# A change to a kernel

A Trainium2 kernel in Tile for eight cores. Each change is traced through the code before it is run; then its result is given, and at the end why.

## The inputs

From the reference program:

~~~python
kernel_name = 'mk_adj_resnorm_d1_adj_r2_8ebe4a'
_drawn_inputs = setup_float32
def setup_float32(seed: int=0):
    np.random.seed(seed)
    _w = jnp.asarray
    def _rec_inputs():
        import jax
        import jax.numpy as jnp
        _gk = jax.random.key(0)
        x = -0.003407 + 1.001 * jax.random.normal(jax.random.fold_in(_gk, 1), (32, 256, 128), jnp.float32)
        _a = jax.random.bernoulli(jax.random.fold_in(_gk, 2), 0.0078125, (32, 256, 256))
        _a = jnp.logical_or(_a, jnp.swapaxes(_a, -1, -2))
        _a = jnp.logical_or(_a, jnp.eye(256, dtype=bool))
        _af = _a.astype(jnp.float32)
        _af = _af * jax.random.uniform(jax.random.fold_in(_gk, 3), (32, 256, 256), jnp.float32, 0.05, 0.999994)
        adj = _af
        return (x, adj)
    x, adj = _rec_inputs()
    def _L0_gnn_setup():
        import jax, jax.numpy as jnp
        import numpy as np
        LN_EPS = 1e-05
        def _layernorm(x, gamma, beta):
            mu = jnp.mean(x, axis=-1, keepdims=True)
            var = jnp.mean(jnp.square(x - mu), axis=-1, keepdims=True)
            return (x - mu) * jax.lax.rsqrt(var + LN_EPS) * gamma + beta
        key = jax.random.key(0)
        ks = jax.random.split(key, 10)
        B, N, D, O = (2, 256, 128, 128)
        node_features = jax.random.normal(ks[0], (B, N, D), dtype=jnp.float32)
        adjacency = jax.random.uniform(ks[1], (B, N, N), dtype=jnp.float32)
        s1 = 1.0 / np.sqrt(2 * D)
        s2 = 1.0 / np.sqrt(D + O)
        W1 = jax.random.uniform(ks[2], (2 * D, O), jnp.float32, -s1, s1)
        b1 = jax.random.uniform(ks[3], (O,), jnp.float32, -s1, s1)
        g1 = jnp.ones((O,), jnp.float32)
        be1 = jnp.zeros((O,), jnp.float32)
        W2 = jax.random.uniform(ks[4], (D + O, O), jnp.float32, -s2, s2)
        b2 = jax.random.uniform(ks[5], (O,), jnp.float32, -s2, s2)
        g2 = jnp.ones((O,), jnp.float32)
        be2 = jnp.zeros((O,), jnp.float32)
        return {'node_features': node_features, 'adjacency': adjacency, 'W1': W1, 'b1': b1, 'g1': g1, 'be1': be1, 'W2': W2, 'b2': b2, 'g2': g2, 'be2': be2}
    _L0_gnn_all = _L0_gnn_setup()
    _L0_gnn_in = {k: v for k, v in _L0_gnn_all.items() if k in ('W1', 'b1', 'g1', 'be1', 'W2', 'b2', 'g2', 'be2')}
    del _L0_gnn_all
    return {'x': x, 'adj': adj, 'L0_gnn_W1': _L0_gnn_in['W1'], 'L0_gnn_b1': _L0_gnn_in['b1'], 'L0_gnn_g1': _L0_gnn_in['g1'], 'L0_gnn_be1': _L0_gnn_in['be1'], 'L0_gnn_W2': _L0_gnn_in['W2'], 'L0_gnn_b2': _L0_gnn_in['b2'], 'L0_gnn_g2': _L0_gnn_in['g2'], 'L0_gnn_be2': _L0_gnn_in['be2']}
def setup_float32(seed=0):
    import zlib
    import numpy as np
    out = dict(_drawn_inputs(seed))
    spreads = {'L0_gnn_g1': (1.0, 0.2),
     'L0_gnn_be1': (0.0, 0.1),
     'L0_gnn_g2': (1.0, 0.2),
     'L0_gnn_be2': (0.0, 0.1)}
    factors = {}
    for name, (base, spread) in spreads.items():
        noise = np.random.default_rng([zlib.crc32(name.encode()), seed]).standard_normal(out[name].shape)
        drawn = base * np.exp(spread * noise) if base else spread * noise
        out[name] = jnp.asarray(drawn.astype(out[name].dtype))
    for name, factor in factors.items():
        out[name] = (out[name] * factor).astype(out[name].dtype)
    return out
def setup_inputs():
    return {k: jnp.asarray(v).astype(jnp.bfloat16) for k, v in setup_float32(0).items()}
~~~

## The kernel

This version passes the check below. Lines that stand in the diff are not repeated here, as marked.

~~~python
import ml_dtypes
import numpy as np
import concourse.bass as bass
import concourse.tile as tile
from concourse import mybir
F32 = mybir.dt.float32
BF16 = mybir.dt.bfloat16
F16 = mybir.dt.float16
I32 = mybir.dt.int32
U16 = mybir.dt.uint16
ALU = mybir.AluOpType
ACTF = mybir.ActivationFunctionType
AX = mybir.AxisListType
NG = 4
# ... lines 15 to 22 stand in the diff
    ax = ("core_a", "core_b", "hbm")
    return {"x": (ax, None, None), "adj": (ax, None, None)}
def _bcast(ap, n):
    return ap[None, :].broadcast_to([n, ap.shape[0]])
def kernel(tc: tile.TileContext, ins: dict, outs: list) -> None:
# ... lines 28 to 39 stand in the diff
    with (
        tc.sbuf_pool(name="const", bufs=1) as cp,
        tc.sbuf_pool(name="work", bufs=2) as wp,
        tc.psum_pool(name="ps", bufs=1) as pp,
# ... lines 44 to 82 stand in the diff
        nc.gpsimd.memset(brow[:], 0.0)
        mhalf = cp.tile([128, 2], F32, name="mhalf")
        nc.gpsimd.memset(mhalf[:], -0.5)
        quarter = cp.tile([128, 1], BF16, name="quarter")
        nc.gpsimd.memset(quarter[:], 0.25 / 128)
        onesb = cp.tile([128, 256], BF16, name="onesb")
        nc.vector.memset(onesb[:], 1.0)
        rank_e = cp.tile([128, OC], F32, name="rank_e")
# ... lines 91 to 109 stand in the diff
                for t in range(2):
                    nc.tensor.transpose(pat[:, jc, t * 128 : (t + 1) * 128], ad[:, t, jc::2], identb)
            mT = wp.tile([128, 2, 256], BF16, name=f"mT{tag}", bufs=bufs)
            nc.vector.tensor_scalar(mT[:], pat[:].bitcast(U16), 0.0, None, op0=ALU.not_equal)
            if cnt is not None:
                for t in range(2):
                    for jc in range(2):
                        cnt(t, jc, mT[:, jc, t * 128 : (t + 1) * 128])
            return mT
        def ranks(mT, bufs, tag, bank="ga"):
            pX = pp.tile([128, 2, 256], F32, name=bank, bufs=3)
            for t in range(2):
                for jc in range(2):
                    nc.tensor.matmul(pX[:, t], mT[:, jc, t * 128 : (t + 1) * 128], U[:, jc], start=(t == 0 and jc == 0), stop=(t == 1 and jc == 1))
            X = wp.tile([128, 2, 256], F32, name=f"X{tag}", bufs=bufs)
            nc.scalar.activation(X[:], pX[:], ACTF.Relu, scale=65536.0)
            Xh = X[:].rearrange("p t j -> p (t j)").bitcast(BF16).rearrange("p (t j b) -> p t j b", t=2, b=2)[:, :, :, 1]
            pXT = pp.tile([128, 2, 256], BF16, name=bank, bufs=3)
            for jc in range(2):
                for t in range(2):
                    nc.tensor.transpose(pXT[:, jc, t * 128 : (t + 1) * 128], Xh[:, t, jc::2], identb)
            XT = wp.tile([128, 2, 256], BF16, name=f"XT{tag}", bufs=bufs)
            nc.vector.tensor_copy(XT[:], pXT[:])
# ... lines 133 to 140 stand in the diff
                nc.tensor.matmul(
                    pcnt[:, g, t : t + 1], mT, onesb[:, 0:1], start=(g == 0 and t == 0 and jc == 0), stop=(g == NG - 1 and t == 1 and jc == 1)
                )
            return cnt
        MT = []
        def neg_mean(w, n, name):
            m = cp.tile([128, 2], F32, name=f"{name}_m")
            nc.vector.reduce_sum(m[0:n], w, axis=AX.X)
            nc.vector.tensor_scalar(m[0:n], m[0:n], -1.0 / 128, None, op0=ALU.mult)
            return m
        m1 = neg_mean(w1[:], 128, "w1")
        w1c = cp.tile([128, 2, 128], BF16, name="w1c")
        m1b = cp.tile([128, 1], F32, name="m1b")
        nc.vector.tensor_scalar(m1b[:], m1[:, 1:2], 2.0, None, op0=ALU.mult)
        nc.scalar.activation(w1c[:, 0], w1[:, 0], ACTF.Identity, bias=m1[:, 0:1])
        nc.scalar.activation(w1c[:, 1], w1[:, 1], ACTF.Identity, bias=m1b[:], scale=2.0)
        w1cg = cp.tile([128, 2, 128], BF16, name="w1cg")
        for h in range(2):
            nc.vector.scalar_tensor_tensor(w1cg[:, h], w1[:, h], m1[:, h : h + 1], vec["g1"][:], op0=ALU.add, op1=ALU.mult)
        def centred_row(out_c, out_g, k, gk, p):
            sm = cp.tile([64, 1], F32, name=f"{k}_s")
            nc.vector.reduce_sum(sm[p : p + 1], vec[k][p : p + 1], axis=AX.X)
            m = cp.tile([64, 1], F32, name=f"{k}_m")
            nc.vector.tensor_scalar(m[p : p + 1], sm[p : p + 1], -1.0 / 128, None, op0=ALU.mult)
# ... lines 165 to 175 stand in the diff
                nc.tensor.transpose(pxt[:, t * 128 : (t + 1) * 128], xg[:, t], identb)
            xt = wp.tile([128, 256], BF16, name=f"xt{tag}", bufs=bufs)
            nc.scalar.copy(xt[:], pxt[:])
            pmt = pp.tile([128, 2, 256], F32, name="ga", bufs=3)
            nc.tensor.matmul(pmt[:, 0], w1c[:, 0], xt[:], start=True, stop=False)
            nc.tensor.matmul(pmt[:, 1], w1c[:, 1], xt[:], start=False, stop=True)
            mt = wp.tile([128, 2, 256], BF16, name="mt")
            nc.scalar.copy(mt[:, 0].rearrange("o (p t) -> o t p", t=2), pmt[:, 0].rearrange("o (t p) -> o t p", t=2))
            nc.scalar.activation(mt[:, 1], pmt[:, 1], ACTF.Identity, bias=b1c2[:])
            sq = wp.tile([128, 2, 256], BF16, name="sq")
            nc.vector.tensor_tensor(sq[:], mt[:], mt[:], op=ALU.mult)
            psq = pp.tile([128, 2], F32, name="ga", bufs=3)
            for t in range(2):
                nc.tensor.matmul(psq[:, t : t + 1], sq[:, 1, t * 128 : (t + 1) * 128], quarter[:], start=(t == 0), stop=(t == 1))
            sqi = wp.tile([128, 2], F32, name="sqi")
            nc.scalar.copy(sqi[:], psq[:])
            pvar = pp.tile([128, 2, 256], F32, name="ga", bufs=3)
            for t in range(2):
                ts = slice(t * 128, (t + 1) * 128)
                nc.tensor.matmul(pvar[:, t], mt[:, 1, ts], mt[:, 0], start=(t == 0), stop=False)
                nc.tensor.matmul(pvar[:, t], onesb[:, 0:128], sq[:, 0], start=False, stop=(t == 1))
            var = wp.tile([128, 2, 256], BF16, name=f"var{tag}", bufs=bufs)
            for t in range(2):
# ... lines 199 to 214 stand in the diff
                nc.vector.tensor_scalar(S[:, k], XT, float((255 - k) * 65536), None, op0=ALU.is_equal)
            return S
        def top8(k1, k2, tag):
            kv = wp.tile([128, 2, 2, 8], F32, name=f"kv{tag}")
            for q, kk in ((0, k1), (1, k2)):
                for t in range(2):
                    nc.vector.max(out=kv[:, q, t], in_=kk[:, t])
            return kv
        def decode(kv, tag):
            kvi = wp.tile([128, 2, 2, 8], I32, name=f"kvi{tag}")
# ... lines 225 to 243 stand in the diff
            D = wp.tile([128, 2 * ns, 128], BF16, name=f"D{tag}", bufs=bufs)
            for t in range(2):
                nc.vector.tensor_tensor(
                    D[:, t * ns : (t + 1) * ns].rearrange("p k (a b) -> p k a b", b=2),
                    idt.rearrange("p (a b) -> p a b", b=2)[:, None].broadcast_to([128, ns, 64, 2]),
                    wb[:, t, 0:ns, None, :].broadcast_to([128, ns, 64, 2]),
                    op=ALU.mult,
                )
            return D
        def std_rows(std, tag, bufs):
# ... lines 254 to 260 stand in the diff
            for h in range(0, ns, 4):
                w = min(4, ns - h)
                c0 = t * ns + h
                pz = pp.tile([128, 4, 128], F32, name="pz", bufs=3)
                nc.tensor.matmul(pz[:, 0:w], identb, mr[:, t, 1][:, None, :].broadcast_to([128, w, 128]), start=True, stop=False)
                for kk in range(w):
                    for jc in range(2):
                        nc.tensor.matmul(pz[:, kk], S[:, h + kk, jc, ts], mr[:, jc, 0], start=False, stop=False)
                nc.tensor.matmul(pz[:, 0:w], stdt[:], be1blk[:, c0 : c0 + w, :], start=False, stop=True)
                msg = wp.tile([128, 4, 128], BF16, name=f"msg{tag}", bufs=4)
                for kk in range(w):
                    nc.scalar.activation(msg[:, kk], pz[:, kk], ACTF.Gelu, scale=rstd[:, c0 + kk : c0 + kk + 1])
                for kk in range(w):
                    k = h + kk
                    nc.tensor.matmul(pagg, msg[:, kk], D[:, c0 + kk], start=(start and k == 0), stop=(stop and last is None and k == ns - 1))
            if last is not None:
                nc.tensor.matmul(pagg, last[0], last[1][:, ts], start=False, stop=stop)
        G = [None] * NG
# ... lines 279 to 295 stand in the diff
        nc.tensor.matmul(poff[:, 0], upper, ov[:], start=True, stop=False)
        nc.tensor.matmul(poff[:, 0, :, 1], onesb[:, 0:128], ov[:, :, 0], start=False, stop=False)
        nc.tensor.matmul(poff[:, 1], onesb[:, 0:128], ov[:], start=False, stop=True)
        tot = cp.tile([128, NG], F32, name="tot")
        nc.vector.reduce_sum(tot[:], poff[:, 1], axis=AX.X)
        fl = cp.tile([128, 1], F32, name="fl")
        nc.vector.reduce_max(fl[:], tot[:], axis=AX.X)
        flag = cp.tile([128, 1], I32, name="flag")
        nc.vector.tensor_scalar(flag[:], fl[:], float(OC), None, op0=ALU.is_gt)
        nf = cp.tile([128, 1], F32, name="nf")
        nc.vector.tensor_scalar(nf[:], fl[:], float(OC), None, op0=ALU.is_le)
        identn = cp.tile([128, 128], BF16, name="identn")
        nc.vector.tensor_scalar(identn[:], identb, nf[:], None, op0=ALU.mult)
        offs = cp.tile([128, NG, 2], F16, name="offs")
        nc.vector.tensor_scalar(offs[:], poff[:, 0], 256.0, None, op0=ALU.min)
        noff = cp.tile([128, NG, 2], BF16, name="noff")
        nc.vector.tensor_scalar(noff[:], offs[:], -65536.0, None, op0=ALU.mult)
        half = cp.tile([128, NG, 2, 2], F16, name="half")
        nc.vector.tensor_scalar(half[:], ov[:, :, :, None].broadcast_to([128, NG, 2, 2]), 0.5, None, op0=ALU.mult)
        mid = cp.tile([128, NG, 2, 2], F16, name="mid")
        nc.vector.scalar_tensor_tensor(
# ... lines 317 to 322 stand in the diff
                aF = wp.tile([128, 2, 256], BF16, name="aF", bufs=1)
                nc.vector.tensor_copy(aF[:], adjs[:, bass.ds(g, 1)].rearrange("p o t j -> p (o t) j"))
# ... lines 325 to 338 stand in the diff
                    kv = top8(k1, k2, "F")
                    for q, kk in ((0, k1), (1, k2)):
                        for t in range(2):
                            nc.vector.match_replace(out=kk[:, t], in_to_replace=kv[:, q, t], in_values=kk[:, t], imm_value=0.0)
# ... lines 343 to 389 stand in the diff
                for t in range(2):
                    nc.tensor.matmul(pov[:, jc], Xh[:, t, jc::2], A[:, 2 * g + t, 0:OC], start=(jc == 0 and t == 0), stop=False)
                    nc.tensor.matmul(pov[:, jc], noff[:, g, t : t + 1].broadcast_to([128, 128]), A[:, 2 * g + t, 0:OC], start=False, stop=False)
            for q, src in ((0, G[g]["var"]), (1, adjs[:, g])):
                for jc in range(2):
                    for t in range(2):
                        nc.tensor.matmul(pov[:, 2 + 2 * q + jc], src[:, t, jc::2], A[:, 2 * g + t, 0:OC], start=False, stop=(q == 1 and jc == 1 and t == 1))
            So = So_all[:, g]
            nc.vector.scalar_tensor_tensor(
                So[:, :, 0:OC], pov[:, 0:2], 1.0 / 65536, rank_e[:, None, :].broadcast_to([128, 2, OC]), op0=ALU.mult, op1=ALU.is_equal
            )
            prod = prod_all[:, g]
            nc.vector.tensor_tensor(
                prod[:, :, 0:OC].rearrange("p (q j) e -> p q j e", q=2),
                pov[:, 2:6].rearrange("p (q j) e -> p q j e", q=2),
                So[:, None, :, 0:OC].broadcast_to([128, 2, 2, OC]),
                op=ALU.mult,
            )
            pw = pp.tile([128, 2], F32, name="pov")
            for q in range(2):
                for jc in range(2):
                    nc.tensor.matmul(pw[:, q : q + 1], prod[:, 2 * q + jc], onesb[:, 0:1], start=(q == 0 and jc == 0), stop=(q == 1 and jc == 1))
            vo = wp.tile([128, 1], F32, name="vo")
            nc.vector.tensor_scalar(vo[:], pw[:, 0:1], EPS, None, op0=ALU.add)
            wo = wp.tile([128, 1], F32, name="wo")
            nc.vector.tensor_scalar(wo[:], pw[:, 1:2], nf[:], None, op0=ALU.mult)
            ro = wp.tile([128, 1], F32, name="ro")
            nc.gpsimd.tensor_tensor(ro[:], vo[:], mhalf[:, 0:1], op=ALU.pow)
            po = pp.tile([128, 128], F32, name="pov")
# ... lines 419 to 426 stand in the diff
            nc.scalar.activation(msgo[:], zo[:], ACTF.Gelu)
            pat = pp.tile([128, 256], BF16, name="pov")
            for t in range(2):
                nc.tensor.transpose(pat[:, t * 128 : (t + 1) * 128], A[:, 2 * g + t], identb)
            WA = wp.tile([128, 256], BF16, name="WA")
            nc.scalar.activation(WA[:], pat[:], ACTF.Copy, scale=wo[:])
            M[g].update(msgo=msgo, WA=WA)
        def msgs(g, ts=(0, 1), bank="pagg"):
            c = M[g]
            mr = G[g]["mr"]
            n = len(ts)
            pagg = pp.tile([128, n, 128], F32, name=bank)
            nc.tensor.matmul(pagg[:].rearrange("p t i -> p (t i)"), identb, aggx[:, g, ts[0] * 128 : (ts[-1] + 1) * 128], start=True, stop=False)
            for t in ts:
                messages(t, KS, c["S"], c["D"], mr, c["stdt"], c["rstd"], pagg[:, t - ts[0]], "M", False, t == ts[-1], last=(c["msgo"][:], c["WA"]))
# ... lines 442 to 453 stand in the diff
            pu = pp.tile([128, n, 256], F32, name="ga", bufs=3)
            ssq = wp.tile([128, n], F32, name=f"ssq{n}")
            junk = wp.tile([128, 128], F32, name="junk")
            s = wp.tile([128, n, 128], F32, name=f"s{n}")
            mv = wp.tile([128, n, 2], F32, name=f"mv{n}")
            osb = cp.tile([128, n, 128], BF16, name=f"osb{g}{ts[0]}")
            for q, t in enumerate(ts):
                nc.tensor.matmul(pu[:, q], xt[:, t * 128 : (t + 1) * 128], w2cg[:, 0].rearrange("p a b -> p (a b)"), start=(q == 0), stop=False)
                nc.tensor.matmul(pu[:, q], onesb[:, 0:128], brow[:].rearrange("p a b -> p (a b)"), start=False, stop=False)
            for q in range(n):
                nc.tensor.matmul(pu[:, q], aggt[:, q], w2cg[:, 1].rearrange("p a b -> p (a b)"), start=False, stop=(q == n - 1))
            for q in range(n):
                nc.scalar.activation(junk[:], pu[:, q, 0:128], ACTF.Square, scale=float(128 ** -0.5), accum_out=ssq[:, q : q + 1])
            r1 = wp.tile([128, n], F32, name=f"r1{n}")
            nc.vector.tensor_scalar(ssq[:], ssq[:], EPS, None, op0=ALU.add)
            nc.gpsimd.tensor_tensor(r1[:], ssq[:], mhalf[:, 0:n], op=ALU.pow)
            st6 = wp.tile([128, n, 6], F32, name=f"st6{n}")
            for q, t in enumerate(ts):
                nc.vector.scalar_tensor_tensor(
                    s[:, q], pu[:, q, 128:256], r1[:, q : q + 1], xbe2[:, g, t], op0=ALU.mult, op1=ALU.add
                )
                nc.vector.bn_stats(st6[:, q], s[:, q])
                nc.vector.bn_aggr(mv[:, q], st6[:, q])
            r3 = wp.tile([128, n], F32, name=f"r3{n}")
            nc.vector.tensor_scalar(r3[:], mv[:, :, 1], EPS, None, op0=ALU.add)
            nc.gpsimd.tensor_tensor(r3[:], r3[:], mhalf[:, 0:n], op=ALU.pow)
            for q in range(n):
                nc.vector.tensor_scalar(osb[:, q], s[:, q], mv[:, q, 0:1], r3[:, q : q + 1], op0=ALU.subtract, op1=ALU.mult)
            q = len(pieces)
            pieces.append((g, ts))
            inc = cc.remote_dma_broadcast_einops(
                every[g][:, :, ts[0] : ts[-1] + 1], osb[:], remote_sem=cc.sems[q], repeat="R p t f -> S p R t f"
# ... lines 486 to 505 stand in the diff
            for q, (g, ts) in enumerate(pieces):
                cc.wait_inc(cc.sems[q], incs[q], acquire=[every[g][:, :, ts[0] : ts[-1] + 1]])
        ovw = out.rearrange("(r g) (p t) d -> g p r (t d)", g=NG, t=2)
        for g in range(NG):
            nc.sync.dma_start(ovw[g], every[g][:].rearrange("p r t d -> p r (t d)"))
~~~

## The check

Each version is built for the chip and then run in the instruction-level simulator with its race detector on. The run must end, and the outputs must be finite and agree with the reference within bounds. A version can fail by a data race, a semaphore race, a deadlock, NaN or inf, wrong values, a read of memory that it has not written, or a refusal by the build. The simulator fills memory that was never written with NaN and refuses most reads of bytes that still belong to an earlier tile. Tile gives a tile its slot at its first write; tiles of one tag take their slots in the order in which the code first writes them, while other ready work may be reordered; a deadlock over slots is found when the kernel is built.

## Change 1, to the kernel above

~~~diff
--- before.py
+++ after.py
@@ -15,8 +15,6 @@
 KS = 8
 OC = 64
 NS = 2 * KS
-NB = NS + 1
-ONE = 32
 EPS = 1e-5
 MAGIC = 0x5F3759DF
 def input_shard_spec():
@@ -28,12 +26,11 @@
     nc = tc.nc
     x, adj = ins["x"], ins["adj"]
     out = outs[0]
-    cb = np.zeros((128, 256 + OC + NB), np.float32)
+    cb = np.zeros((128, 256 + OC + NS), np.float32)
     cb[:, 0:128] = np.eye(128)
     cb[:, 128:256] = np.triu(np.ones((128, 128)), 1)
     cb[:, 256 : 256 + OC] = np.arange(OC)
     cb[0:NS, 256 + OC : 256 + OC + NS] = np.eye(NS)
-    cb[ONE, 256 + OC :] = 1.0
     cbd = nc.inline_tensor(cb.astype(ml_dtypes.bfloat16), name="consts_b")
     u = 255.0 * np.eye(256) - np.triu(np.ones((256, 256)), 1)
     cud = nc.inline_tensor(u.astype(ml_dtypes.bfloat16).reshape(128, 2, 256), name="consts_u")
@@ -44,39 +41,39 @@
     ):
         xs = cp.tile([128, NG, 2, 128], BF16, name="xs")
         adjs = cp.tile([128, NG, 2, 256], BF16, name="adjs")
-        ch = cp.tile([128, 256 + OC + NB], BF16, name="ch")
+        ch = cp.tile([128, 256 + OC + NS], BF16, name="ch")
         U = cp.tile([128, 2, 256], BF16, name="U")
         w1 = cp.tile([128, 2, 128], BF16, name="w1")
         w2 = cp.tile([128, 2, 128], BF16, name="w2")
         vec = {}
-        for k, rows in (("g1", 128), ("b1", 64), ("be1", 128), ("g2", 128), ("be2", 128), ("b2", 1)):
+        for k, rows in (("g1", 128), ("b1", 1), ("be1", 128), ("g2", 128), ("be2", 128), ("b2", 1)):
             vec[k] = cp.tile([rows, 128], BF16, name=f"v_{k}")
-        def load_adj(eng, g):
-            eng.dma_start(adjs[:, g], adj[g].rearrange("(p t) j -> p t j", t=2))
-        def load_vec(eng, k):
-            eng.dma_start(vec[k][:], _bcast(ins[f"L0_gnn_{k}"], vec[k].shape[0]))
         b1col = cp.tile([128, 1], BF16, name="b1col")
-        load_adj(nc.sync, 0)
+        warm = cp.tile([128, 1], F32, name="warm")
+        def load_adj(g):
+            nc.sync.dma_start(adjs[:, g], adj[g].rearrange("(p t) j -> p t j", t=2))
+        def load_vec(k):
+            nc.sync.dma_start(vec[k][:], _bcast(ins[f"L0_gnn_{k}"], vec[k].shape[0]))
+        load_adj(0)
         nc.scalar.dma_start(w1[:], ins["L0_gnn_W1"].rearrange("(t p) o -> p t o", p=128))
         nc.sync.dma_start(ch[:], cbd[:])
         nc.scalar.dma_start(xs[:, 0:2], x[0:2].rearrange("g (p t) d -> p g t d", t=2))
         nc.sync.dma_start(U[:], cud[:])
-        load_vec(nc.scalar, "g1")
-        load_adj(nc.sync, 1)
-        nc.scalar.dma_start(b1col[:], ins["L0_gnn_b1"].rearrange("(p o) -> p o", o=1))
-        load_adj(nc.sync, 2)
-        load_adj(nc.sync, 3)
-        load_vec(nc.gpsimd, "b1")
-        load_vec(nc.gpsimd, "be1")
+        load_vec("be1")
+        load_adj(1)
+        nc.sync.dma_start(b1col[:], ins["L0_gnn_b1"].rearrange("(p o) -> p o", o=1))
+        load_vec("g1")
+        load_adj(2)
+        load_adj(3)
+        load_vec("b1")
         nc.sync.dma_start(xs[:, 2:4], x[2:4].rearrange("g (p t) d -> p g t d", t=2))
         nc.sync.dma_start(w2[:], ins["L0_gnn_W2"].rearrange("(t p) o -> p t o", p=128))
         for k in ("b2", "g2", "be2"):
-            load_vec(nc.sync, k)
+            load_vec(k)
         identb = ch[:, 0:128]
         upper = ch[:, 128:256]
         iota_e = ch[:, 256 : 256 + OC]
         sel = ch[:, 256 + OC :]
-        warm = cp.tile([128, 1], F32, name="warm")
         nc.vector.memset(warm[:], 0.0)
         nc.scalar.activation(warm[:], warm[:], ACTF.Gelu)
         brow = cp.tile([128, 2, 128], BF16, name="brow")
@@ -91,19 +88,24 @@
         nc.vector.tensor_scalar(rank_e[:], iota_e, -1.0, 255.0 - KS, op0=ALU.mult, op1=ALU.add)
         aggx = cp.tile([128, NG, 256], BF16, name="aggx")
         nc.vector.memset(aggx[:], 0.0)
-        rowv = cp.tile([64, 128], BF16, name="rowv")
-        nc.vector.memset(rowv[:], 0.0)
+        b1row = cp.tile([128, 128], BF16, name="b1row")
+        nc.vector.memset(b1row[:], 0.0)
         A = cp.tile([128, 2 * NG, 128], BF16, name="A")
         nc.gpsimd.memset(A[:, :, OC:], 0.0)
         So_all = cp.tile([128, NG, 2, 128], BF16, name="So_all")
         nc.gpsimd.memset(So_all[:, :, :, OC:], 0.0)
         prod_all = cp.tile([128, NG, 4, 128], BF16, name="prod_all")
         nc.gpsimd.memset(prod_all[:, :, :, OC:], 0.0)
-        be1blk = cp.tile([128, NB, 128], BF16, name="be1blk")
+        be1blk = cp.tile([128, NS, 128], BF16, name="be1blk")
         nc.vector.memset(be1blk[:], 0.0)
         stds = cp.tile([128, NG, 128], BF16, name="stds")
         nc.vector.memset(stds[:], 0.0)
-        nc.vector.memset(stds[:, :, ONE : ONE + 1], 1.0)
+        nc.gpsimd.tensor_tensor(
+            be1blk[0:NS],
+            sel[0:NS, :, None].broadcast_to([NS, NS, 128]),
+            vec["be1"][0:NS, None, :].broadcast_to([NS, NS, 128]),
+            op=ALU.mult,
+        )
         def edges(ad, bufs, tag, cnt=None):
             pat = pp.tile([128, 2, 256], BF16, name="pz", bufs=3)
             for jc in range(2):
@@ -133,8 +135,8 @@
             return X, Xh, XT
         def keys(X, bits, bufs, tag):
             k = wp.tile([128, 2, 256], F32, name=tag, bufs=bufs)
-            nc.gpsimd.tensor_tensor(k[:], X[:], bits.bitcast(U16), op=ALU.add)
-            return k
+            i = nc.gpsimd.tensor_tensor(k[:], X[:], bits.bitcast(U16), op=ALU.add)
+            return k, i
         pcnt = pp.tile([128, NG, 2], F32, name="pov")
         def counter(g):
             def cnt(t, jc, mT):
@@ -165,11 +167,12 @@
             if out_c is not None:
                 nc.vector.tensor_scalar(out_c, vec[k][p : p + 1], m[p : p + 1], None, op0=ALU.add)
             nc.vector.scalar_tensor_tensor(out_g, vec[k][p : p + 1], m[p : p + 1], vec[gk][p : p + 1], op0=ALU.add, op1=ALU.mult)
-        pb1 = pp.tile([128, 1], F32, name="ga", bufs=3)
-        nc.tensor.matmul(pb1[:], onesb[:, 0:128], b1col[:], start=True, stop=True)
         b1c2 = cp.tile([128, 1], F32, name="b1c2")
-        nc.vector.scalar_tensor_tensor(b1c2[:], pb1[:], -1.0 / 128, b1col[:], op0=ALU.mult, op1=ALU.add)
-        nc.vector.tensor_scalar(b1c2[:], b1c2[:], 2.0, None, op0=ALU.mult)
+        def bias_col():
+            pb1 = pp.tile([128, 1], F32, name="ga", bufs=3)
+            nc.tensor.matmul(pb1[:], onesb[:, 0:128], b1col[:], start=True, stop=True)
+            nc.vector.scalar_tensor_tensor(b1c2[:], pb1[:], -1.0 / 128, b1col[:], op0=ALU.mult, op1=ALU.add)
+            nc.vector.tensor_scalar(b1c2[:], b1c2[:], 2.0, None, op0=ALU.mult)
         def proj(xg, bufs, tag):
             pxt = pp.tile([128, 256], BF16, name="ga", bufs=3)
             for t in range(2):
@@ -199,16 +202,17 @@
                 nc.scalar.activation(var[:, t], pvar[:, t], ACTF.Relu, scale=1.0 / 128, bias=sqi[:, t : t + 1])
             pmr = pp.tile([128, 2, 256], F32, name="ga", bufs=3)
             for t in range(2):
-                nc.tensor.matmul(pmr[:, t], xt[:, t * 128 : (t + 1) * 128], w1cg[:].rearrange("p a b -> p (a b)"), start=(t == 0), stop=(t == 1))
+                nc.tensor.matmul(pmr[:, t], xt[:, t * 128 : (t + 1) * 128], w1cg[:].rearrange("p a b -> p (a b)"), start=(t == 0), stop=False)
+                nc.tensor.matmul(pmr[:, t, 128:256], onesb[:, 0:128], b1row[:], start=False, stop=(t == 1))
             mr = wp.tile([128, 2, 2, 128], BF16, name=f"mr{tag}", bufs=bufs)
             nc.scalar.copy(mr[:].rearrange("p a b c -> p a (b c)"), pmr[:])
             return dict(xt=xt, mr=mr, var=var)
         def rank(g, bank="ga"):
             X, Xh, XT = ranks(MT[g], NG, "", bank)
-            G[g] = dict(X=X, Xh=Xh, XT=XT, k1=keys(X, adjs[:, g], NG, "k1"))
+            G[g] = dict(X=X, Xh=Xh, XT=XT, k1=keys(X, adjs[:, g], NG, "k1")[0])
         def prep(g):
             G[g].update(proj(xs[:, g], NG, ""))
-            G[g]["k2"] = keys(G[g]["X"], G[g]["var"][:], NG, "k2")
+            G[g]["k2"], G[g]["k2i"] = keys(G[g]["X"], G[g]["var"][:], NG, "k2")
         def select(XT, ns, tag, bufs):
             S = wp.tile([128, ns, 2, 256], BF16, name=tag, bufs=bufs)
             for k in range(ns):
@@ -225,19 +229,22 @@
             nc.vector.tensor_copy(kvi[:], kv[:])
             low = kvi[:].rearrange("p q t k -> p (q t k)").bitcast(BF16).rearrange("p (q t k b) -> p q t k b", q=2, t=2, b=2)
             return low[:, 0, :, :, 0], low[:, 1, :, :, 0]
-        def rsqrt(ve, n, tag):
+        def rsqrt(ve, n, tag, half_std):
             yi = wp.tile([128, n], I32, name=f"yi{tag}")
             nc.vector.tensor_scalar(yi[:], ve.bitcast(I32), 1, None, op0=ALU.logical_shift_right)
             nc.vector.tensor_scalar(yi[:], yi[:], -1.0, float(MAGIC), op0=ALU.mult, op1=ALU.add)
             y = yi[:].bitcast(F32)
+            h = wp.tile([128, n], F32, name=f"nh{tag}")[:]
+            nc.vector.scalar_tensor_tensor(h, ve, 0.5, y, op0=ALU.mult, op1=ALU.mult)
             for it in range(2):
-                a = wp.tile([128, n], F32, name=f"na{tag}")
-                nc.vector.tensor_tensor(a[:], y, y, op=ALU.mult)
-                nc.vector.scalar_tensor_tensor(a[:], a[:], -0.5, ve, op0=ALU.mult, op1=ALU.mult)
+                r = wp.tile([128, n], F32, name=f"nr{tag}{it}")
+                nc.vector.tensor_tensor(r[:], h, y, op=ALU.mult)
+                h2 = half_std if it else wp.tile([128, n], F32, name=f"nh{tag}{it}")[:]
+                si = nc.vector.scalar_tensor_tensor(h2, r[:], -1.5, h, op0=ALU.add, op1=ALU.mult)
                 y2 = wp.tile([128, n], F32, name=f"ny{tag}{it}")
-                nc.vector.scalar_tensor_tensor(y2[:], a[:], 1.5, y, op0=ALU.add, op1=ALU.mult)
-                y = y2[:]
-            return y2
+                nc.vector.scalar_tensor_tensor(y2[:], r[:], -1.5, y, op0=ALU.add, op1=ALU.mult)
+                y, h = y2[:], h2
+            return y2, si
         def diag(idt, w2, ns, tag, bufs):
             wb = wp.tile([128, 2, 8, 2], BF16, name=f"wb{tag}")
             nc.vector.tensor_copy(wb[:], w2[:, :, :, None].broadcast_to([128, 2, 8, 2]))
@@ -254,7 +261,7 @@
             pst = pp.tile([128, 128], BF16, name="pov")
             nc.tensor.transpose(pst[:], std, identb)
             stdt = wp.tile([128, 128], BF16, name=f"stdt{tag}", bufs=bufs)
-            nc.vector.tensor_copy(stdt[:], pst[:])
+            nc.vector.tensor_scalar(stdt[:], pst[:], 2.0, None, op0=ALU.mult)
             return stdt
         def messages(t, ns, S, D, mr, stdt, rstd, pagg, tag, start, stop, last=None):
             ts = slice(t * 128, (t + 1) * 128)
@@ -279,17 +286,11 @@
         MT.append(edges(adjs[:, 0], NG, "", counter(0)))
         MT.append(edges(adjs[:, 1], NG, "", counter(1)))
         rank(0, "pz")
+        bias_col()
+        centred_row(None, b1row[0:1], "b1", "g1", 0)
         prep(0)
         MT.append(edges(adjs[:, 2], NG, "", counter(2)))
         MT.append(edges(adjs[:, 3], NG, "", counter(3)))
-        nc.vector.tensor_copy(rowv[0:NS], vec["be1"][0:NS])
-        centred_row(None, rowv[ONE : ONE + 1], "b1", "g1", ONE)
-        nc.gpsimd.tensor_tensor(
-            be1blk[0:64],
-            sel[0:64, :, None].broadcast_to([64, NB, 128]),
-            rowv[:, None, :].broadcast_to([64, NB, 128]),
-            op=ALU.mult,
-        )
         ov = cp.tile([128, NG, 2], BF16, name="ov")
         nc.vector.tensor_scalar(ov[:], pcnt[:], -float(KS), 0.0, op0=ALU.add, op1=ALU.max)
         poff = pp.tile([128, 2, NG, 2], F32, name="pov")
@@ -317,6 +318,19 @@
             mid[:], half[:], -0.5, offs[:, :, :, None].broadcast_to([128, NG, 2, 2]), op0=ALU.add, op1=ALU.add
         )
         rank(1, "pz")
+        prep(1)
+        M = {}
+        def stats(g):
+            kv = top8(G[g]["k1"], G[g]["k2"], "M")
+            w2f, v = decode(kv, "M")
+            ve = wp.tile([128, NS], F32, name="ve")
+            nc.vector.tensor_scalar(ve[:].rearrange("p (t k) -> p t k", t=2), v[:, :, 0:KS], EPS, None, op0=ALU.add)
+            rstd, si = rsqrt(ve[:], NS, "M", stds[:, g, 0:NS])
+            stdt = std_rows(stds[:, g], "M", 2)
+            M[g] = dict(S=select(G[g]["XT"][:], KS, "S", 2), w2f=w2f, stdt=stdt, rstd=rstd)
+        stats(0)
+        rank(2)
+        prep(2)
         rv = nc.values_load(flag[0:1, 0:1], min_val=0, max_val=1)
         with tc.If(rv > 0):
             with tc.For_i(0, NG, 1) as g:
@@ -325,14 +339,13 @@
                 xF = wp.tile([128, 2, 128], BF16, name="xF", bufs=1)
                 nc.vector.tensor_copy(xF[:], xs[:, bass.ds(g, 1)].rearrange("p o t j -> p (o t) j"))
                 X, _, XT = ranks(edges(aF[:], 1, "F"), 1, "F")
-                k1 = keys(X, aF[:], 1, "k1F")
+                k1, _ = keys(X, aF[:], 1, "k1F")
                 c = proj(xF, 1, "F")
-                k2 = keys(X, c["var"][:], 1, "k2F")
+                k2, _ = keys(X, c["var"][:], 1, "k2F")
                 acc = wp.tile([128, 256], F32, name="accF", bufs=1)
                 nc.vector.memset(acc[:], 0.0)
                 std = wp.tile([128, 128], BF16, name="stdF", bufs=1)
                 nc.vector.memset(std[:], 0.0)
-                nc.vector.memset(std[:, ONE : ONE + 1], 1.0)
                 with tc.For_i(0, 32, 1):
                     S = select(XT[:], 8, "SF", 1)
                     nc.vector.tensor_scalar(XT[:], XT[:], 8.0 * 65536, None, op0=ALU.add)
@@ -343,47 +356,43 @@
                     w2f, v = decode(kv, "F")
                     ve = wp.tile([128, 16], F32, name="veF")
                     nc.vector.tensor_scalar(ve[:], v.rearrange("p t k -> p (t k)"), EPS, None, op0=ALU.add)
-                    rstd = rsqrt(ve[:], 16, "F")
+                    rstd, _ = rsqrt(ve[:], 16, "F", std[:, 0:16])
                     D = diag(identb, w2f, 8, "F", 1)
-                    nc.vector.tensor_tensor(std[:, 0:16], ve[:], rstd[:], op=ALU.mult)
                     stdt = std_rows(std[:], "F", 1)
                     pagg = pp.tile([128, 256], F32, name="pagg")
                     for t in range(2):
                         messages(t, 8, S, D, c["mr"], stdt, rstd, pagg[:, t * 128 : (t + 1) * 128], "F", t == 0, t == 1)
                     nc.vector.tensor_tensor(acc[:], acc[:], pagg[:], op=ALU.add)
                 nc.vector.tensor_copy(aggx[:, bass.ds(g, 1)].rearrange("p o f -> p (o f)"), acc[:])
-        E4 = [128, 2 * NG, OC // 2, 2]
-        dd = cp.tile([128, 2 * NG, OC], F16, name="dd")
-        nc.vector.tensor_tensor(
-            dd[:].rearrange("p c (a b) -> p c a b", b=2),
-            iota_e.rearrange("p (a b) -> p a b", b=2)[:, None].broadcast_to(E4),
-            mid[:].rearrange("p g t b -> p (g t) b")[:, :, None, :].broadcast_to(E4),
-            op=ALU.subtract,
-        )
-        dsq = cp.tile([128, 2 * NG, OC], BF16, name="dsq")
-        nc.vector.tensor_tensor(dsq[:], dd[:], dd[:], op=ALU.mult)
-        hsq = cp.tile([128, NG, 2, 2], BF16, name="hsq")
-        nc.vector.tensor_tensor(hsq[:], half[:], half[:], op=ALU.mult)
-        nc.vector.tensor_tensor(
-            A[:, :, 0:OC].rearrange("p c (a b) -> p c a b", b=2), dsq[:].rearrange("p c (a b) -> p c a b", b=2), hsq[:].rearrange("p g t b -> p (g t) b")[:, :, None, :].broadcast_to(E4), op=ALU.is_lt
-        )
+        def overflow_lists():
+            E4 = [128, 2 * NG, OC // 2, 2]
+            dd = cp.tile([128, 2 * NG, OC], F16, name="dd")
+            nc.vector.tensor_tensor(
+                dd[:].rearrange("p c (a b) -> p c a b", b=2),
+                iota_e.rearrange("p (a b) -> p a b", b=2)[:, None].broadcast_to(E4),
+                mid[:].rearrange("p g t b -> p (g t) b")[:, :, None, :].broadcast_to(E4),
+                op=ALU.subtract,
+            )
+            dsq = cp.tile([128, 2 * NG, OC], BF16, name="dsq")
+            nc.vector.tensor_tensor(dsq[:], dd[:], dd[:], op=ALU.mult)
+            hsq = cp.tile([128, NG, 2, 2], BF16, name="hsq")
+            nc.vector.tensor_tensor(hsq[:], half[:], half[:], op=ALU.mult)
+            nc.vector.tensor_tensor(
+                A[:, :, 0:OC].rearrange("p c (a b) -> p c a b", b=2), dsq[:].rearrange("p c (a b) -> p c a b", b=2), hsq[:].rearrange("p g t b -> p (g t) b")[:, :, None, :].broadcast_to(E4), op=ALU.is_lt
+            )
         w2cg = cp.tile([128, 2, 2, 128], BF16, name="w2cg")
         xbe2 = cp.tile([128, NG, 2, 128], F32, name="xbe2")
-        M = {("S", 0): select(G[0]["XT"][:], KS, "S", 2)}
-        def pre(g):
+        def late():
+            centred_row(brow[0:1, 0], brow[0:1, 1], "b2", "g2", 0)
+            m2 = neg_mean(w2[:], 128, "w2")
+            for h in range(2):
+                nc.scalar.activation(w2cg[:, h, 0], w2[:, h], ACTF.Identity, bias=m2[:, h : h + 1])
+                nc.vector.scalar_tensor_tensor(w2cg[:, h, 1], w2[:, h], m2[:, h : h + 1], vec["g2"][:], op0=ALU.add, op1=ALU.mult)
+        def over(g):
             mr = G[g]["mr"]
-            kv = top8(G[g]["k1"], G[g]["k2"], "M")
-            w2f, v = decode(kv, "M")
-            ve = wp.tile([128, NS], F32, name="ve")
-            nc.vector.tensor_scalar(ve[:].rearrange("p (t k) -> p t k", t=2), v[:, :, 0:KS], EPS, None, op0=ALU.add)
-            rstd = rsqrt(ve[:], NS, "M")
-            si = nc.vector.tensor_tensor(stds[:, g, 0:NS], ve[:], rstd[:], op=ALU.mult)
-            stdt = std_rows(stds[:, g], "M", 2)
-            D = diag(identn[:], w2f, KS, "M", 2)
-            M[g] = dict(S=M.pop(("S", g)), D=D, stdt=stdt, rstd=rstd)
-            if g + 1 < NG:
-                with tc.issue_after(si.ins):
-                    M["S", g + 1] = select(G[g + 1]["XT"][:], KS, "S", 2)
+            M[g]["D"] = diag(identn[:], M[g]["w2f"], KS, "M", 2)
+            if g == 0:
+                overflow_lists()
             Xh = G[g]["Xh"]
             pov = pp.tile([128, 6, OC], F32, name="pov")
             for jc in range(2):
@@ -419,8 +428,7 @@
             for jc in range(2):
                 nc.tensor.matmul(po[:], So[:, jc], mr[:, jc, 0], start=(jc == 0), stop=False)
             for t in range(2):
-                nc.tensor.matmul(po[:], A[:, 2 * g + t], mr[:, t, 1], start=False, stop=False)
-            nc.tensor.matmul(po[:], stdt[:], be1blk[:, NS], start=False, stop=True)
+                nc.tensor.matmul(po[:], A[:, 2 * g + t], mr[:, t, 1], start=False, stop=(t == 1))
             zo = wp.tile([128, 128], F32, name="zo")
             nc.vector.scalar_tensor_tensor(zo[:], po[:], ro[:], vec["be1"][:], op0=ALU.mult, op1=ALU.add)
             msgo = wp.tile([128, 128], BF16, name="msgo")
@@ -442,12 +450,6 @@
             aggt = wp.tile([128, n, 128], BF16, name=f"aggt{n}")
             nc.scalar.copy(aggt[:], pagg[:])
             c["aggt", ts[0]] = aggt
-        def late():
-            centred_row(brow[0:1, 0], brow[0:1, 1], "b2", "g2", 0)
-            m2 = neg_mean(w2[:], 128, "w2")
-            for h in range(2):
-                nc.scalar.activation(w2cg[:, h, 0], w2[:, h], ACTF.Identity, bias=m2[:, h : h + 1])
-                nc.vector.scalar_tensor_tensor(w2cg[:, h, 1], w2[:, h], m2[:, h : h + 1], vec["g2"][:], op0=ALU.add, op1=ALU.mult)
         def update(g, ts=(0, 1)):
             xt, aggt = G[g]["xt"], M[g]["aggt", ts[0]]
             n = len(ts)
@@ -486,20 +488,24 @@
             )
             incs.append(inc)
         def residual():
-            nc.gpsimd.tensor_tensor(
-                xbe2[:].rearrange("p g t d -> p (g t) d"),
-                xs[:].rearrange("p g t d -> p (g t) d"),
-                vec["be2"][:, None, :].broadcast_to([128, 2 * NG, 128]),
-                op=ALU.add,
-            )
+            with tc.issue_after(G[3]["k2i"].ins):
+                for h in range(2):
+                    nc.gpsimd.tensor_tensor(
+                        xbe2[:, 2 * h : 2 * h + 2].rearrange("p g t d -> p (g t) d"),
+                        xs[:, 2 * h : 2 * h + 2].rearrange("p g t d -> p (g t) d"),
+                        vec["be2"][:, None, :].broadcast_to([128, NG, 128]),
+                        op=ALU.add,
+                    )
         pieces, incs = [], []
         every = [cp.tile([128, 8, 2, 128], BF16, name=f"every{g}") for g in range(NG)]
         with tc.collective(
             replica_groups=[list(range(8))], shared_outs=[e[:] for e in every], sems=NG + 1
         ) as cc:
             for step in (
-                (prep, 1), (pre, 0), (late,), (rank, 2), (prep, 2), (residual,), (pre, 1), (msgs, 0), (update, 0),
-                (rank, 3), (prep, 3), (pre, 2), (msgs, 1), (update, 1), (pre, 3), (msgs, 2), (update, 2),
+                (over, 0), (stats, 1), (late,), (rank, 3), (prep, 3), (residual,), (msgs, 0),
+                (over, 1), (stats, 2), (update, 0), (msgs, 1),
+                (over, 2), (stats, 3), (update, 1), (msgs, 2),
+                (over, 3), (update, 2),
                 (msgs, 3, (0,)), (msgs, 3, (1,), "pov"), (update, 3, (0,)), (update, 3, (1,)),
             ):
                 step[0](*step[1:])
~~~

### Trace

**Step 1. The hunks, in order.**
- Constants: `NB` and `ONE` go; `cb` and `ch` become 256+64+16 = 336 columns.
- Loads: `b1` gets 1 row; all vectors move to the sync queue; `warm` is allocated earlier.
- `rowv` becomes `b1row` [128,128]; `be1blk` is [128,16,128] and is filled early on Pool; the ones column of `stds` goes.
- `keys` returns a pair; `pb1` (tag `ga`) moves into `bias_col`.
- `proj` adds a `b1row` matmul into `pmr[:, t, 128:256]`.
- `rsqrt` carries a half-std `h` and writes `half_std`; new tags `nh*`, `nr*`. `std_rows` scales by 2.
- `bias_col`, the b1 row, `prep(1)`, `stats(0)`, `rank(2)`, `prep(2)` stand before the If; `pre` splits into `stats` and `over`.
- `overflow_lists` becomes a function, `late` moves up, `po` loses a matmul, `residual` splits in two under `issue_after`, and the steps are reordered.

**Step 2. Do removed names survive?** `NB`, `ONE` and `rowv` were used in `cb`, `ch`, `be1blk`, `stds`, `stdF`, the copy of `be1` into `rowv` and the `centred_row` call; the `po` matmul used the column `be1blk[:, NS]`. Each is replaced or deleted in the diff. `M["S", g]` was used by `pre` alone, and `pre` is gone. `stdt` is not read in `over`; `msgs` takes it from `c["stdt"]`, which `stats` sets. Callers of `keys`: `rank` takes `[0]`, `prep` unpacks two, and the loop unpacks `k1, _` and `k2, _`. Callers of `rsqrt`: two, both unpacking two values. No stale name is found.

**Step 3. `be1blk`.** `sel = ch[:, 320:336]` and `cb[0:16, 320:336] = eye(16)`. The Pool multiply has output [16,16,128], `sel[0:16,:,None]` broadcast along the last dim, and `vec["be1"][0:16,None,:]` along the middle. So `be1blk[k,k,:] = be1`. Rows 16 to 127 come from the earlier vector `memset`. All operands are bf16 in SBUF starting at partition 0, so the rule that GpSimd has no PSUM access is not touched. `ch` and `vec["be1"]` are loaded in code order before the read, and Tile tracks those writes. In `messages`, slices `c0 : c0 + w` reach at most 8+4+4 = 16 columns, inside the new size.

**Step 4. Is b1 now counted once everywhere?** Formerly row 32 of `stdt` was 1 and carried b1 into `pz` and `po`. Now `onesb[:, 0:128]` times `b1row` sums 128 rows, of which only row 0 is nonzero, so every partition of `pmr[:, t, 128:256]` gains (b1 − mean)·g1. That is half 1, stored in `mr[:, t, 1]`. `messages` adds `mr[:, t, 1]` once per slot through `identb`. `over` adds it through the selector `A[:, 2*g+t]`: a filled column e picks one row of one t, hence b1 once. An empty column picks nothing; its message then lacks b1, but the same empty column of `A` transposed makes that row of `WA` zero. Its value is finite: vo = 1e-5 gives ro near 316, times po = 0, plus be1. The F loop uses the same `proj`, so it also has b1 once.

**Step 5. The PSUM bits of `pmr`.** [128,2,256] fp32 is 2 KiB, one bank. t=0: the first matmul has `start=True`, clears the bank's bits and writes columns 0–255; the second adds to 128–255, whose bits are set. t=1: start is False and the bits of 256–511 are clear, so it overwrites; the b1 matmul then adds, with `stop=True`. That is what the Trainium skill's PSUM page says for flags 0: add where set, overwrite where clear. The matmuls are on TensorE in order, and the `mr` copy reads after the last.

**Step 6. Who writes `b1row` and `b1c2` before `proj`?** `bias_col()` and `centred_row(None, b1row[0:1], "b1", "g1", 0)` stand just before `prep(0)`. `vec["b1"]` has one row and p=0 reads `[0:1]`; `sm` and `m` are [64,1], written at row 0. `g1` is also read at row 0, so both inputs start in one quadrant. `b1row` is zeroed on the vector engine first. The names `b1_s` and `b1_m` occur once. Closed by those two calls.

**Step 7. The Newton loop.** Let y0 be the guess and h0 = 0.5·ve·y0. Trip 0: r = h0·y0 = 0.5·ve·y0²; h1 = (r−1.5)h0 and y1 = (r−1.5)y0, both negative. Could the sign survive? Trip 1: r = h1·y1 is positive, near 0.5; h2 = (r−1.5)h1 and y2 = (r−1.5)y1 multiply two negatives and become positive. The old step was (1.5 − 0.5·ve·y²)·y, the same magnitude. h2 = 0.5·ve·y2, half the std, written in bf16 to `stds[:, g, 0:16]` or `std[:, 0:16]`. `std_rows` doubles it after the transpose, exact in bf16. Columns 16 to 127 remain at memset zero. `h2 = half_std if it else ...` picks `half_std` on the last trip; nothing reads h afterwards. Output [128,16] matches `ve`.

**Step 8. Slots of two, tags `S`, `stdtM`, `nyM1`, `kviM`.** stats(0) takes slot 0, stats(1) slot 1. stats(2) needs slot 0 back: its readers are msgs(0) for S, stdt, rstd and over(0)'s `diag` for `w2f`. The order is over 0, stats 1, …, msgs 0, over 1, stats 2, so all stand earlier. stats(3) follows over 1 and msgs 1; it fits. `DM`, `msgo`, `WA`: over(2) comes after msgs 0 and over(3) after msgs 2. `aggt2`: one write and one update at a time, within two. In `rsqrt` each new tag is written once per call and read within it. No wait on a slot points at later code.

**Step 9. PSUM tags.** `pz` 3, `ga` 3, `pov` 1 and `pagg` 1 make eight banks. `pov` sequence: `pcnt`, read by `ov`; `poff`, read by `tot` and `offs`; `pst` of stats(0), read by `stdt`; the F-loop `pst`; then in over(0) pov, pw, po, pat; then `pst` of stats(1). Every reader precedes the next writer and depends on nothing behind it. `pb1` in `ga` is read by one vector instruction before prep(0) writes its first `ga` tile. `pagg` of msgs(1) waits for the copy into `aggt`, which stands in msgs(0).

**Step 10. Are the moved producers early enough?** stats(1) needs rank(1) and prep(1): both before the If. stats(2) needs rank(2) and prep(2): also there. stats(3) needs rank 3 and prep 3, in the first step row. `overflow_lists` runs in over(0) before the first matmul with `A[..., 0:OC]`; `mid` and `half` were written before. `late` fills `w2cg` and `brow` before update(0). msgs(0) reads `aggx` after the If, where the loop may write it.

**Step 11. `residual` and `issue_after`.** `G[3]["k2i"]` is set in prep(3), the step right before it. Could the edge make a cycle? k2 of graph 3 depends on rank and proj of graph 3, never on `xbe2`; its slots number four. The edge is between Pool instructions. Halves: `xbe2[:, 0:2]` and `[:, 2:4]` give [128,4,128], matching the `be2` broadcast with NG = 4, and cover all four graphs before update(0). Later Pool `pow` instructions do not feed k2 of graph 3.

**Step 12. Space.** The new small tiles in `rsqrt` add 1 KiB; `be1blk` loses 256 bytes. Growth is small.

**Step 13. Weighing.** No suspicion has turned into a fault. The riskiest new access is the b1 matmul into `pmr[:, t, 128:256]`, closed by the single `start=(t == 0)` on that bank together with `b1row`'s memset and fill before `prep(0)`. The next is the sign in `rsqrt`, closed by two trips of the loop. What remains is the builder's handling of work placed before the If, which the printed lines give no reason to doubt. The forecast is a pass.

Verdict before the run: it passes the check (chance of passing: 87 in 100).

### Result

The version passed the check.

## Why change 1 passed

A near version read memory that it had not written, or went out of bounds:

~~~text
concourse.bass_interp.WorkerFailure: Worker process crashed during simulation: 1 (exit code 1), 2 (exit code 1), 3 (exit code 1), 4 (exit code 1), 5 (exit code 1), 6 (exit code 1), 7 (exit code 1), 8 (exit code 1)
Worker 1 raised RuntimeError: Attempt to read data for sbuf tensor xbe2_555 (id: 100) accessed memory that's uninitialized
(The other workers' errors are in this exception's `raised`, and on stderr.)
~~~

From that version to this one (the hunks that bear on the fault; 6 others are left out):

~~~diff
--- before.py
+++ after.py
@@ -288,8 +288,8 @@
         rank(0, "pz")
         bias_col()
+        centred_row(None, b1row[0:1], "b1", "g1", 0)
         prep(0)
         MT.append(edges(adjs[:, 2], NG, "", counter(2)))
         MT.append(edges(adjs[:, 3], NG, "", counter(3)))
-        centred_row(None, b1row[0:1], "b1", "g1", 0)
         ov = cp.tile([128, NG, 2], BF16, name="ov")
         nc.vector.tensor_scalar(ov[:], pcnt[:], -float(KS), 0.0, op0=ALU.add, op1=ALU.max)
@@ -491,10 +489,12 @@
             incs.append(inc)
         def residual():
-            nc.gpsimd.tensor_tensor(
-                xbe2[:].rearrange("p g t d -> p (g t) d"),
-                xs[:].rearrange("p g t d -> p (g t) d"),
-                vec["be2"][:, None, :].broadcast_to([128, 2 * NG, 128]),
-                op=ALU.add,
-            )
+            with tc.issue_after(G[3]["k2i"].ins):
+                for h in range(2):
+                    nc.gpsimd.tensor_tensor(
+                        xbe2[:, 2 * h : 2 * h + 2].rearrange("p g t d -> p (g t) d"),
+                        xs[:, 2 * h : 2 * h + 2].rearrange("p g t d -> p (g t) d"),
+                        vec["be2"][:, None, :].broadcast_to([128, NG, 128]),
+                        op=ALU.add,
+                    )
         pieces, incs = [], []
         every = [cp.tile([128, 8, 2, 128], BF16, name=f"every{g}") for g in range(NG)]
@@ -503,6 +503,8 @@
         ) as cc:
             for step in (
-                (prep, 1), (pre, 0), (rank, 2), (prep, 2), (pre, 1), (msgs, 0), (update, 0),
-                (rank, 3), (prep, 3), (residual,), (pre, 2), (msgs, 1), (update, 1), (pre, 3), (msgs, 2), (update, 2),
+                (over, 0), (stats, 1), (late,), (rank, 3), (prep, 3), (residual,), (msgs, 0),
+                (over, 1), (stats, 2), (update, 0), (msgs, 1),
+                (over, 2), (stats, 3), (update, 1), (msgs, 2),
+                (over, 3), (update, 2),
                 (msgs, 3, (0,)), (msgs, 3, (1,), "pov"), (update, 3, (0,)), (update, 3, (1,)),
             ):
~~~

The place most easily broken is `xbe2`. `update` reads `xbe2[:, g, t]`, and only `residual` writes it. Tile takes dependencies from code order, so a read coded ahead of the write has no producer, and the write is ordered after it. That rule rests on the step list and Tile's access history; the message names the tensor.

In the near version the list ran `(msgs, 0), (update, 0),` and only on its next line `(prep, 3), (residual,)`. `update(0)` therefore read bytes nobody had written, and every worker failed; the message printed gives worker 1's error, uninitialized `xbe2_555`. Here `(residual,)` stands in the first row, before `(msgs, 0)` and `(update, 0)`. Its two halves cover graphs 0 to 3. `issue_after(G[3]["k2i"].ins)` is satisfied because `(prep, 3)` is the step just before. The passing kernel had `(residual,)` after `(prep, 2)`, also ahead of `(update, 0)`.

The near version also called `centred_row(None, b1row[0:1], "b1", "g1", 0)` after `prep(0)`, so graph 0's `pmr` would have added the zeros of the memset, if `proj` there already held the `b1row` matmul (its lines are not printed). Likely wrong values behind the reported fault, not run; the call now precedes `prep(0)`.

On a chip. No chip run of this version is shown, and a pass in the simulator leaves that open.

The trace in hindsight. The forecast was right. Step 11 decided it: the halves of `xbe2` cover all four graphs "before update(0)", which is exactly what the near version lacked. Step 6 closed the other moved producer, `b1row`, by the call just before `prep(0)`. The recounts hold: `[:, 2 * h : 2 * h + 2]` gives 4 rows of 128, matching NG = 4; the tags make 3+3+1+1 = 8 banks; two Newton trips return both signs to positive. Step 13 ranked the `pmr` matmul as the riskiest access, while the near failure lay in the step order. The pass settles its doubt about work placed before the If, for the simulator.

To carry over. When a list of steps that trace kernel code is reordered, check for each shared tile that the step writing it is coded before the first step reading it; Tile cannot supply a producer that comes later.
